# A change to a kernel

A Trainium2 kernel in raw Bass. Each change is traced through the code before it is run; then its result is given, and at the end why.

## The inputs

From the reference program:

~~~python
kernel_name = 'mk_adaln_d1_jaxref_r8_c681f4'
~~~

The reference program's inputs, by name, type and shape:

~~~text
L0_attn_x: float32 [8, 512, 128]
L0_attn_w_qkv: float32 [384, 128]
L0_attn_w_out: float32 [128, 128]
L0_attn_b_out: float32 [128]
L0_ffn_k0: bool [256, 512]
L0_ffn_k1: bool [512, 512]
L0_ffn_k2: bool [512, 128]
L0_ffn_s0: float32 []
L0_ffn_s1: float32 []
L0_ffn_s2: float32 []
L0_c: float32 [8, 128]
L0_wmod: float32 [128, 768]
~~~

## The kernel

This version passes the check below. Parts that the changes do not touch are left out, as marked.

~~~python
from contextlib import ExitStack
import numpy as np
import concourse.bass as bass
from concourse import mybir
F32 = mybir.dt.float32
F32R = mybir.dt.float32r
U8 = mybir.dt.uint8
ALU = mybir.AluOpType
ACT = mybir.ActivationFunctionType
RSQRT = ACT.Abs_reciprocal_sqrt
AX_X = mybir.AxisListType.X
P = 128
B = 8
S = 512
D = 128
H = 16
HD = D // H
QUAD = 4
NQ = H // QUAD
TB = S // P
HALF = 2 * S
F = 512
KC = F // P
PARTS = 2
EPS = 1e-5
SCALE = HD ** -0.5
C_HI = -1634.0 / 1024.0
C_LO = -3091.0 / 2.0 ** 23
ROOT = 1.0 + C_HI + C_LO
SQ_SHIFT = -1.5 * ROOT
CUB_ADD = 3.0 + 0.75 * ROOT * ROOT
R_PROD = 4 * HD
R_MAX = R_PROD
R_CON = R_MAX + 2
ROWS = 64
PLACES_Q = ((0, 2), (1, 3))
PLACES_K = ((0, 1), (2, 3))
FIRST_UNITS = 12
GROUPS = B * H
RING = 4
AHEAD = 7
BEHIND = 2
AV_BEHIND = 5
LOADS = 4
FIRST = -1
CHUNKS = 4
assert CHUNKS == KC == TB
MAIN = [
    ("hT", 1, [(0, "c", 4)]), ("q", 1, [(0, "d", 4)]), ("k", 1, [(1, "d", 4)]),
    ("l1_0", -2, [(2, "c", 1), (2, "d", 1), (3, "c", 1), (3, "d", 1)]),
    ("l1_1", -2, [(4, "c", 1), (4, "d", 1), (5, "c", 1), (5, "d", 1)]),
    ("l1_2", -2, [(6, "c", 1), (6, "d", 1), (7, "c", 1), (7, "d", 1)]),
# ... lines 53 to 56 left out
    ("l0_0", -1, [(14, "c", 4)]), ("l0_1", -1, [(14, "d", 4)]),
    ("l0_2", -1, [(15, "c", 4)]), ("l0_3", -1, [(15, "d", 4)]),
]
MISC = {b: MAIN for b in range(FIRST, B - 1)}
MISC[B - 1] = [
    ("l1_0", -2, [(0, "c", 1), (0, "d", 1), (1, "c", 1), (1, "d", 1)]),
    ("l1_1", -2, [(2, "c", 1), (2, "d", 1), (3, "c", 1), (3, "d", 1)]),
    ("l1_2", -2, [(4, "c", 1), (4, "d", 1), (5, "c", 1), (5, "d", 1)]),
    ("l1_3", -2, [(6, "c", 1), (6, "d", 1), (7, "c", 1), (7, "d", 1)]),
    ("x1", -1, [(8, "c", 4)]),
    ("y", -2, [(9, "c", 1), (9, "d", 1), (10, "c", 1), (10, "d", 1)]),
    ("h2T", -1, [(11, "d", 4)]),
    ("l0_0", -1, [(12, "c", 4)]), ("l0_1", -1, [(12, "d", 4)]),
    ("l0_2", -1, [(13, "c", 4)]), ("l0_3", -1, [(13, "d", 4)]),
    ("l1_0", -1, [(14, "c", 1), (14, "d", 1), (15, "c", 1), (15, "d", 1)]),
]
MISC[B] = [
    ("l1_1", -2, [(0, "c", 4)]), ("l1_2", -2, [(2, "c", 2), (4, "d", 2)]), ("l1_3", -2, [(5, "c", 4)]),
    ("x1", -1, [(8, "a", 4)]), ("y", -2, [(8, "c", 4)]), ("h2T", -1, [(11, "c", 4)]),
    ("l0_0", -1, [(12, "a", 4)]), ("l0_1", -1, [(12, "c", 4)]),
    ("l0_2", -1, [(13, "a", 4)]), ("l0_3", -1, [(13, "c", 4)]),
# ... lines 78 to 83 left out
BY_DVE = ("x1", "y")
MAIN_AT = {"xbg": 6, "wog": 5, "den_sq": 6, "den_inv": 7, "att": 7, "st2": 9, "mv2": 10, "rs2": 11, "x1n": 11,
           "w2g": 8, "st1": 6, "mv1": 7, "rs1": 9, "xn": 10}
AT = {b: MAIN_AT for b in range(FIRST, B)}
AT[B - 1] = MAIN_AT | {"w2g": 4, "mv2": 9, "rs2": 10, "x1n": 10}
AT[B] = MAIN_AT | {"w2g": 2, "st2": 8, "mv2": 8, "rs2": 9, "x1n": 9}
AT[B + 1] = MAIN_AT | {"w2g": 0}
TAIL = ("att", "x1n")
def live(beta):
    return 0 <= beta < B
def group(m):
    i = m % QUAD
    return m // H, m % H // QUAD, i % 2, i // 2 * 2
def logits_at(m, u):
    i = m % QUAD
    return m // H, m % H // QUAD, i // 2, i % 2 * 2 + u
def adaln_block(nc, x, w_qkv, w_out, b_out, k0, k1, k2, s0, s1, s2, c, wmod, out):
    x_t = x.rearrange("b (t p) d -> p (b t) d", p=P)
    parts_q = nc.dram_tensor("parts_q", (NQ, 2, HD, 4, 2, S), F32, kind="Internal").ap()
    parts_k = nc.dram_tensor("parts_k", (NQ, 2, HD, 4, 2, S), F32, kind="Internal").ap()
    gate_rows = nc.dram_tensor("gate_rows", (B, 3 * D), F32, kind="Internal").ap()
    out_t = out.rearrange("b (t p) d -> p (b t) d", p=P)
    with ExitStack() as ctx:
        def sb(name, shape, dt=F32):
            return ctx.enter_context(nc.sbuf_tensor(name, shape, dt))
        def sem(name):
            return ctx.enter_context(nc.semaphore(name))
        Z = ctx.enter_context(nc.psum_tensor("Z", [P, 2, HALF], F32))
        SA = ctx.enter_context(nc.psum_tensor("SA", [P, 2, S], F32))
        OP = ctx.enter_context(nc.psum_tensor("OP", [P, S], F32))
        MB = ctx.enter_context(nc.psum_tensor("MB", [P, S], F32))
        QH = sb("QH", [P, 2 * NQ, S], F32R)
        KH = sb("KH", [P, 2 * NQ, S], F32R)
        QL = sb("QL", [P, 2 * NQ, S], F32R)
# ... lines 118 to 122 left out
        SQ = sb("SQ", [P, PARTS, S], F32R)
        SK = sb("SK", [P, PARTS, S], F32R)
        mx = sb("mx", [P, 2, QUAD * TB])
        mp = sb("mp", [QUAD * TB, 2, PARTS, P], F32R)
        OT = sb("OT", [P, 2, S])
        nd = sb("nd", [P, 2, S])
        num, den = nd[:, 0, :], nd[:, 1, :]
        xa = sb("xa", [P, TB, D])
        xn = sb("xn", [P, TB, D])
        hT = sb("hT", [P, S])
# ... lines 133 to 137 left out
        x1 = sb("x1", [P, TB, D])
        x1k = sb("x1k", [P, TB, D])
        x1n = sb("x1n", [P, TB, D])
        h2T = sb("h2T", [P, S])
# ... lines 142 to 150 left out
        ident = sb("ident", [P, P])
# ... lines 152 to 154 left out
        mv1 = sb("mv1", [P, TB, 2])
        rs1 = sb("rs1", [P, TB])
        st2 = sb("st2", [P, TB, 6])
        mv2 = sb("mv2", [P, TB, 2])
        rs2 = sb("rs2", [P, TB])
        shift = sb("shift", [P, 1])
        eps4 = sb("eps4", [P, TB])
        half4 = sb("half4", [P, TB])
        stage = prob[:, 0, :]
# ... lines 164 to 196 left out
        s_gate = sem("s_gate")
# ... lines 198 to 204 left out
        s_wog = sem("s_wog")
        s_w2g = sem("s_w2g")
        s_hi = sem("s_hi")
        s_parts = {n: sem("s_parts_" + n) for n in "qk"}
        s_z = sem("s_z")
        s_sq = sem("s_sq")
        s_cv = sem("s_cv")
        s_fp = sem("s_fp")
        s_p = sem("s_p")
        s_pv = sem("s_pv")
        s_a = sem("s_a")
        s_mx = sem("s_mx")
        s_mt = sem("s_mt")
        s_mh = sem("s_mh")
        s_mp = sem("s_mp")
        s_con = sem("s_con")
        s_rows = sem("s_rows")
        s_mrow = [sem(f"s_mrow{g}") for g in range(NQ)]
        s_qk = [sem(f"s_qk{g}") for g in range(NQ)]
# ... lines 224 to 229 left out
        s_made = {m[0]: sem("made_" + m[0]) for m in MAIN}
        s_taken = {m[0]: sem("taken_" + m[0]) for m in MAIN}
# ... lines 232 to 235 left out
        s_rs1 = sem("s_rs1")
        s_ve1 = sem("s_ve1")
        s_ve2 = sem("s_ve2")
        s_xn = sem("s_xn")
        s_st2 = sem("s_st2")
        s_mv2 = sem("s_mv2")
        s_rs2 = sem("s_rs2")
        s_x1n = sem("s_x1n")
        s_x1k = sem("s_x1k")
        s_dsq = sem("s_dsq")
        s_dinv = sem("s_dinv")
        s_att = sem("s_att")
        s_out = sem("s_out")
        def need(eng, s, n):
            if n > 0:
                eng.wait_ge(s, n)
        order = [(b, i) for b in range(FIRST, B + 2) for i, m in enumerate(MISC[b]) if live(b + m[1])]
        late = [(b, i) for b, i in order if b >= B]
        banks = [MB[:, :], SA[:, 0, :], SA[:, 1, :]]
        def bank_of(b, i):
            if b == FIRST and MISC[b][i][0] == "k":
                return SA[:, 0, :], None
            if (b, i) in late:
                k = late.index((b, i))
                if 0 < k < len(banks):
                    return banks[k], None
                if k:
                    return banks[k % len(banks)], late[k - len(banks)]
            at = order.index((b, i)) - 1
            if at >= 0 and order[at][0] == FIRST and MISC[FIRST][order[at][1]][0] == "k":
                at -= 1
            return MB[:, :], order[at] if at >= 0 else None
        def unit_bank(m, u):
            k = 2 * m + u
            return Z[:, k % 3 - 1, :].rearrange("p (e s) -> p e s", e=2) if k < FIRST_UNITS and k % 3 else SA
        def unit_before(m, u):
            k = 2 * m + u
            return 2 * (k - 2) if k <= FIRST_UNITS else 2 * k
        def alone(m):
            return m % QUAD == 0 and 2 * m >= FIRST_UNITS
        def steps(body):
            for s in range(FIRST * H, (B + 2) * H):
                body(s)
        def at(s, name, beta_off, b, n):
            return AT[b][name] == n and live(b + beta_off)
        block = ctx.enter_context(nc.Block())
        def write_parts(eng, name, beta):
            src, dst, places = (SQ, parts_q, PLACES_Q) if name == "q" else (SK, parts_k, PLACES_K)
            for a in range(PARTS):
                if a == 0:
                    eng.wait_ge(s_hi, 2 * beta + "qk".index(name) + 1)
                else:
                    eng.wait_ge(s_taken[name], beta + 1)
                for place in places[a]:
                    to = dst[:, :, :, place].rearrange("g e d r s -> (g e d) r s")
                    eng.dma_start(to, src[:, a, :].bitcast(F32)).then_inc(s_parts[name], 16)
        def read_parts(eng, to, of, g, s_done):
            for e in range(2):
                eng.dma_start(to[ROWS * e:ROWS * e + R_PROD, 2 * g:2 * g + 2, :].bitcast(F32),
                              of[g, e].rearrange("d c r s -> (d c) (r s)")).then_inc(s_done[g], 16)
        def pe_setup(pe):
            pe.wait_ge(s_id, 2)
            pe.wait_ge(s_silu, 3)
            nc.tensor.transpose(MB[:, 0:B], c_sil, ident[0:B, 0:B]).then_inc(s_csT, 1)
            pe.wait_ge(ld_w, 3 * 16)
            for i in range(4):
                mm = nc.tensor.transpose(SA[:, 0, i * D:(i + 1) * D], w_rows[:, i, :], ident[:, :])
            mm.then_inc(s_wT, 1)
            pe.wait_ge(s_csil, 1)
            for n, i in enumerate((0, 1, 3, 4)):
                mm = nc.tensor.matmul(MB[:, 64 + n * B:64 + (n + 1) * B], wm[:, i * D:(i + 1) * D], csil,
                                 start=True, stop=True)
            mm.then_inc(s_modp, 1)
            pe.wait_ge(s_mod, 1)
            pe.wait_ge(s_wcp, 1)
        def pe_gates(pe):
            for n, i in enumerate((2, 5)):
                mm = nc.tensor.matmul(SA[0:B, 1, n * D:(n + 1) * D], csil, wm[:, i * D:(i + 1) * D],
                                      start=True, stop=True)
            mm.then_inc(s_gatep, 1)
        def misc_product(pe, b, i, chunks):
# ... lines 317 to 360 left out
            elif name == "y":
                if first:
                    pe.wait_ge(s_w2g, beta + 1)
                    for m in range(KC):
                        pe.wait_ge(s_taken[f"l1_{m}"], beta + 1)
                for t in chunks:
                    for kc in range(KC):
                        mm = nc.tensor.matmul(bank4[:, t, :], hid[1][:, kc, t * P:(t + 1) * P], W2G[:, kc, :],
                                              start=(kc == 0), stop=(kc == KC - 1))
            if last:
                mm.then_inc(s_made[name], 1)
        def pe_step(pe, s):
            b, n = s // H, s % H
            def misc(place):
                for i, (_, off, pieces) in enumerate(MISC[b]):
                    done = 0
                    for step, where, count in pieces:
                        if (step, where) == (n, place) and live(b + off):
                            misc_product(pe, b, i, range(done, done + count))
                        done += count
            def scores(m, h):
                if not 0 <= m < GROUPS:
                    return
                beta, g, r, tb = group(m)
                if m % QUAD == 0 and h == 0:
                    pe.wait_ge(s_qh[g], (beta + 1) * 2 * 16)
                    pe.wait_ge(s_mrow[g], (beta + 1) * 2 * PARTS * 16)
                if m == 0:
                    if h == 0:
                        pe.wait_ge(s_rows, 2 * 16)
                    pe.wait_ge(s_mx, 2 * FIRST_UNITS - 2 + 2 * h)
                else:
                    pe.wait_ge(s_cv, 2 * (m - 1) + h + 1)
                keys = slice((tb + h) * P, (tb + h + 1) * P)
                for e in range(2):
                    rows = slice(ROWS * e, ROWS * (e + 1))
                    mm = nc.tensor.matmul(Z[:, h, e * S:(e + 1) * S], KH[rows, 2 * g + r, keys], QH[rows, 2 * g + r, :],
                                          start=True, stop=True)
                mm.then_inc(s_z, 1)
            def logits(m, u, heads):
                if not 0 <= m < GROUPS:
                    return
                beta, g, r, qt = logits_at(m, u)
                if heads[0] == 0:
                    if m == 0 and u == 0:
                        pe.wait_ge(s_gate, 1)
                    if m % QUAD == 0 and u == 0:
                        pe.wait_ge(s_qk[g], (beta + 1) * LOADS * 16)
                    need(pe, s_mx, unit_before(m, u))
                    if m % QUAD == 0 and u == 1 and not alone(m):
                        need(pe, s_mp, m // QUAD)
                else:
                    need(pe, s_mp, m // QUAD)
                for e in heads:
                    rows = slice(ROWS * e, ROWS * (e + 1))
                    nc.tensor.matmul(unit_bank(m, u)[:, e, :], QL[rows, 2 * g + r, qt * P:(qt + 1) * P],
                                     KH[rows, 2 * g + r, :], start=True, stop=True).then_inc(s_a, 1)
            def maxima_across(m):
                if 0 <= m < GROUPS and m % QUAD == QUAD - 1:
                    pe.wait_ge(s_mx, 4 * (m + 1))
                    nc.tensor.transpose(SA[0:QUAD * TB, 1, 0:P], mx[:, m // QUAD % 2, :], ident[:, :]).then_inc(s_mt, 1)
            def with_v(s):
                quad, tb = (s - AV_BEHIND) // QUAD, (s - AV_BEHIND) % QUAD
                if not 0 <= quad < B * NQ:
                    return
                g = quad % NQ
                if tb % 2 == 0:
                    pe.wait_ge(s_p, QUAD * quad + tb + 2)
                if tb == 0:
                    pe.wait_ge(s_vq, quad + 1)
                    need(pe, s_ot, quad)
                for j in range(QUAD):
                    hh = QUAD * g + j
                    slot = prob[:, tb // 2 * 2 + j // 2, :].rearrange("p (h e q) -> p h e q", h=2, e=2)
                    mm = nc.tensor.matmul(OP[32 * j:32 * j + 2 * HD, :], Vq[:, tb, hh, :, :].rearrange("p d a -> p (d a)"),
                                          slot[:, tb % 2, j % 2, :],
                                          start=(tb == 0), stop=(tb == TB - 1), skip_group_check=True)
                mm.then_inc(s_pv, 1)
            m = s + AHEAD
            scores(s + 1, 0)
            if alone(m):
                logits(m, 0, (1,))
            misc("a")
            logits(m, 1, (0, 1))
            with_v(s)
            scores(s + 1, 1)
            misc("c")
            maxima_across(m)
            logits(m + 1, 0, (0,) if alone(m + 1) else (0, 1))
            misc("d")
            if b == FIRST and n == 1:
                pe_gates(pe)
        @block.tensor
        def _(pe):
            pe_setup(pe)
            steps(lambda s: pe_step(pe, s))
        def act_setup(act):
            nc.scalar.preload_act_table_set("natural_log_exp_and_others")
            act.wait_ge(ld_c, 16)
            nc.scalar.activation(c_exp, c_rows, ACT.Exp, scale=-1.0).then_inc(s_cexp, 1)
            nc.scalar.preload_act_table_set("abs_reciprocal_sqrt_and_small")
            act.wait_ge(s_shift, 1)
            act.wait_ge(s_mod, 3)
        def act_step(act, s):
            b, n = s // H, s % H
            def square_of(m, h):
                if 0 <= m < GROUPS:
                    i = 2 * m + h
                    act.wait_ge(s_z, i + 1)
                    need(act, s_cv, i - 1)
                    nc.scalar.activation(sq[:, h, :], Z[:, h, :], ACT.Square, bias=shift[:, 0:1]).then_inc(s_sq, 1)
            def prob_of(m):
                if 0 <= m < GROUPS:
                    act.wait_ge(s_fp, m + 1)
                    if m == 0:
                        act.wait_ge(s_wts, 2)
                        act.wait_ge(s_W0, 2)
                        act.wait_ge(s_gw, 16)
                    if m >= RING:
                        act.wait_ge(s_pv, QUAD * ((m - RING) // QUAD) + 2 * (m % QUAD // 2 + 1))
                    nc.scalar.activation(prob[:, m % RING, :], cub[:, m % RING].rearrange("p a n -> p (a n)"), RSQRT)\
                        .then_inc(s_p, 1)
            def take(place):
                for i, (name, off, pieces) in enumerate(MISC[b]):
                    beta = b + off
                    if pieces[-1][:2] == (n, place) and live(beta) and name not in BY_DVE:
                        bank = bank_of(b, i)[0]
                        act.wait_ge(s_made[name], beta + 1)
                        if name == "hT":
                            need(act, s_made["v"], beta)
                            nc.scalar.activation(hT[:, :], bank, ACT.Identity, scale=mod[:, 1, beta:beta + 1],
                                                 bias=mod[:, 0, beta:beta + 1]).then_inc(s_taken["hT"], 1)
                        elif name in "qk":
                            dst = SQ if name == "q" else SK
                            need(act, s_parts[name], beta * 4 * 16)
                            nc.scalar.activation(dst[:, 0, :], bank, ACT.Copy, scale=SCALE if name == "q" else 1.0)\
                                .then_inc(s_hi, 1)
                        elif name == "v":
                            need(act, s_vq, NQ * beta)
                            nc.scalar.activation(Vn[:, :, :, :].rearrange("p t h d -> p (t h d)"), bank, ACT.Copy)\
                                .then_inc(s_taken["v"], 1)
                        elif name == "h2T":
                            need(act, s_made["l0_3"], beta)
                            nc.scalar.activation(h2T[:, :], bank, ACT.Identity, scale=mod[:, 3, beta:beta + 1],
                                                 bias=mod[:, 2, beta:beta + 1]).then_inc(s_taken["h2T"], 1)
                        else:
                            layer, j = int(name[1]), int(name[3])
                            if j == 0:
                                need(act, s_made["y" if layer else "l1_3"], beta)
                            nc.scalar.activation(hid[layer][:, j, :], bank, ACT.Relu, scale=sv[:, layer:layer + 1])\
                                .then_inc(s_taken[name], 1)
            def take_numerators(s):
                quad, tb = (s - AV_BEHIND) // QUAD, (s - AV_BEHIND) % QUAD
                if 0 <= quad < B * NQ and tb == TB - 1:
                    act.wait_ge(s_pv, QUAD * (quad + 1))
                    need(act, s_gat[quad % 2], quad // 2 * QUAD * 16)
                    nc.scalar.activation(OT[:, quad % 2, :], OP[:, :], ACT.Copy).then_inc(s_ot, 1)
            square_of(s + 1, 0)
            take("a")
# ... lines 520 to 537 left out
        def _(act):
            act_setup(act)
            steps(lambda s: act_step(act, s))
# ... lines 541 to 580 left out
        def dve_gates(dve):
# ... lines 582 to 597 left out
            nc.vector.tensor_scalar(g_row[:, 2 * D:3 * D], g_sign[:, D:2 * D], sv[0:B, 2:3], None, ALU.mult)\
                .then_inc(s_gate, 1)
            nc.vector.tensor_scalar(sv[:, 0:2], sv[:, 0:2], 2.0, None, ALU.mult).then_inc(s_sv, 1)
            nc.vector.memset(OP[:, :], 0.0)
            dve.wait_ge(s_sv, 1)
            dve.wait_ge(ld_k, 3 * 16)
            nc.vector.tensor_tensor(W0[:, :], k0u[:, 0, :], k0u[:, 1, :], ALU.subtract).then_inc(s_W0, 1)
            dve.wait_ge(s_W0, 1)
            nc.vector.tensor_scalar(W0[:, :], W0[:, :], 2.0, None, ALU.mult).then_inc(s_W0, 1)
        def dve_step(dve, s):
            b, n = s // H, s % H
            def cubic(m, h):
                if 0 <= m < GROUPS:
                    dve.wait_ge(s_sq, 2 * m + h + 1)
                    need(dve, s_p, m + 1 - RING)
                    if m == 0 and h == 0:
                        dve.wait_ge(s_rows, 2 * 16)
                    nc.vector.scalar_tensor_tensor(cub[:, m % RING, h, :], sq[:, h, :], CUB_ADD, Z[:, h, :],
                                                   ALU.add, ALU.mult).then_inc(s_cv, 1)
            def maxima(m, u, heads):
                if not 0 <= m < GROUPS:
                    return
                _, _, r, qt = logits_at(m, u)
                dve.wait_ge(s_a, 4 * m + 2 * u + heads[-1] + 1)
                if m % QUAD == 0 and u == 0:
                    need(dve, s_mt, m // QUAD - 1)
                to = mx[:, m // QUAD % 2, :].rearrange("p (e c) -> p e c", e=2)[:, heads[0]:heads[-1] + 1, TB * r + qt]
                nc.vector.tensor_reduce(to, unit_bank(m, u)[:, heads[0]:heads[-1] + 1, :], AX_X, ALU.max)\
                    .then_inc(s_mx, len(heads))
            def take_maxima(m):
                if not (0 < m <= GROUPS and m % QUAD == 0):
                    return
                quad = m // QUAD - 1
                i = quad % 2
                dve.wait_ge(s_mt, quad + 1)
                if quad >= 2:
                    dve.wait_ge(s_mrow[(quad - 2) % NQ], ((quad - 2) // NQ + 1) * 2 * PARTS * 16)
                nc.vector.tensor_scalar(mp[:, i, 0, :], SA[0:QUAD * TB, 1, 0:P], -1.0, None, ALU.mult).then_inc(s_mh, 1)
                dve.wait_ge(s_mh, quad + 1)
                nc.vector.scalar_tensor_tensor(mp[:, i, 1, :], SA[0:QUAD * TB, 1, 0:P], -1.0,
                                               mp[:, i, 0, :].bitcast(F32), ALU.mult, ALU.subtract).then_inc(s_mp, 1)
            def split(b, n):
                for i, (name, off, pieces) in enumerate(MISC[b]):
                    beta = b + off
                    if name in "qk" and (pieces[-1][0] + 1) % H == n and live(beta):
                        src = SQ if name == "q" else SK
                        dve.wait_ge(s_hi, 2 * beta + "qk".index(name) + 1)
                        nc.vector.scalar_tensor_tensor(src[:, 1, :], bank_of(b, i)[0], SCALE if name == "q" else 1.0,
                                                       src[:, 0, :].bitcast(F32), ALU.mult, ALU.subtract)\
                            .then_inc(s_taken[name], 1)
            def take(b, n, places):
                for i, (name, off, pieces) in enumerate(MISC[b]):
                    beta = b + off
                    if not (name in BY_DVE and pieces[-1][0] == n and pieces[-1][1] in places and live(beta)):
                        continue
                    bank4 = bank_of(b, i)[0].rearrange("p (t d) -> p t d", t=TB)
                    dve.wait_ge(s_made[name], beta + 1)
                    if name == "x1":
                        dve.wait_ge(s_xbg, beta + 1)
                        need(dve, s_x1k, beta)
                        need(dve, s_x1n, beta)
                        nc.vector.tensor_tensor(x1[:, :, :], bank4, xb[:, :, :], ALU.add).then_inc(s_taken["x1"], 1)
                    else:
                        need(dve, s_x1k, beta + 1)
                        need(dve, s_out, 16 * beta)
                        nc.vector.tensor_tensor(y[:, :, :], bank4, x1k[:, :, :], ALU.add).then_inc(s_taken["y"], 1)
            def misc():
                if at(s, "st1", 2, b, n):
                    dve.wait_ge(s_xa, 16 * (b + 3))
                    for t in range(TB):
                        bn = nc.vector.bn_stats(st1[:, t, :], xa[:, t, :])
                    bn.then_inc(s_st1, 1)
                if at(s, "mv1", 2, b, n):
                    dve.wait_ge(s_st1, b + 3)
                    need(dve, s_xn, b + 2)
                    for t in range(TB):
                        bn = nc.vector.bn_aggr(mv1[:, t, :], st1[:, t, :])
                    bn.then_inc(s_mv1, 1)
                if at(s, "st2", -1, b, n):
                    dve.wait_ge(s_taken["x1"], b)
                    for t in range(TB):
                        bn = nc.vector.bn_stats(st2[:, t, :], x1[:, t, :])
                    bn.then_inc(s_st2, 1)
                if at(s, "mv2", -1, b, n):
                    dve.wait_ge(s_st2, b)
                    need(dve, s_x1n, b - 1)
                    for t in range(TB):
                        bn = nc.vector.bn_aggr(mv2[:, t, :], st2[:, t, :])
                    bn.then_inc(s_mv2, 1)
                if b == B and at(s, "att", -1, b, n):
                    dve.wait_ge(s_dinv, b)
                    nc.vector.tensor_tensor(num, num, den, ALU.mult).then_inc(s_att, 1)
                if b == B and at(s, "x1n", -1, b, n):
                    dve.wait_ge(s_rs2, b)
                    need(dve, s_made["h2T"], b - 1)
                    for t in range(TB):
                        last = nc.vector.tensor_scalar(x1n[:, t, :], x1[:, t, :], mv2[:, t, 0:1], rs2[:, t:t + 1],
                                                       ALU.subtract, ALU.mult)
                    last.then_inc(s_x1n, 1)
            m = s + AHEAD
            cubic(s, 0)
            take_maxima(m)
            if alone(m):
                maxima(m, 0, (0,))
                maxima(m, 0, (1,))
            else:
                maxima(m, 0, (0, 1))
            split(b, n)
            if s > FIRST * H:
                take((s - 1) // H, (s - 1) % H, "cd")
            cubic(s, 1)
            maxima(m, 1, (0, 1))
            take(b, n, "a")
            misc()
            if b == FIRST and n == 3:
                dve_gates(dve)
        @block.vector
        def _(dve):
            dve_setup(dve)
            steps(lambda s: dve_step(dve, s))
        def root_of(pool, beta, mv, rs, s_ve, s_done):
            nc.gpsimd.tensor_tensor(rs[:, :], mv[:, :, 1], eps4[:, :], ALU.add).then_inc(s_ve, 1)
            pool.wait_ge(s_ve, beta + 1)
            nc.gpsimd.tensor_tensor(rs[:, :], rs[:, :], half4[:, :], ALU.pow).then_inc(s_done, 1)
        def pool_setup(pool):
            nc.gpsimd.memset(ident[:, :], 0.0).then_inc(s_id, 1)
            pool.wait_ge(s_id, 1)
            nc.gpsimd.affine_select(out=ident[:, :], in_=ident[:, :], compare_op=ALU.not_equal, fill=1.0, base=0,
                                    pattern=[[-1, P]], channel_multiplier=1).then_inc(s_id, 1)
            nc.gpsimd.memset(const_q, C_LO).then_inc(s_con, 1)
            pool.wait_ge(s_con, 1)
            nc.gpsimd.memset(const_q[0:2 * NQ], C_HI).then_inc(s_con, 1)
            pool.wait_ge(s_shift, 1)
            pool.wait_ge(s_mv1, 1)
            root_of(pool, 0, mv1, rs1, s_ve1, s_rs1)
            nc.gpsimd.memset(Vq[:, :, :, :, :], 1.0).then_inc(s_one, 1)
            pool.wait_ge(ld_k, 3 * 16)
            nc.gpsimd.tensor_scalar(W1[:, :, :], k1u, 2.0, -1.0, ALU.mult, ALU.add).then_inc(s_wts, 1)
            nc.gpsimd.tensor_scalar(W2[:, :, :], k2u, 2.0, -1.0, ALU.mult, ALU.add).then_inc(s_wts, 1)
            nc.gpsimd.memset(QL[:, :, :].bitcast(F32), 0.0).then_inc(s_one, 1)
            nc.gpsimd.memset(QH[:, :, :].bitcast(F32), 0.0).then_inc(s_one, 1)
        def pool_step(pool, s):
            b, n = s // H, s % H
            def square_of(m):
                if 0 <= m < GROUPS:
                    pool.wait_ge(s_cv, 2 * (m + 1))
                    ff = cub[:, m % RING].rearrange("p a n -> p (a n)")
                    nc.gpsimd.tensor_tensor(ff, ff, ff, ALU.mult).then_inc(s_fp, 1)
            def normalise(beta, src, mv, rs, dst, s_rs, s_free, s_done):
                pool.wait_ge(s_rs, beta + 1)
                need(pool, s_free, beta)
                for t in range(TB):
                    last = nc.gpsimd.tensor_scalar(dst[:, t, :], src[:, t, :], mv[:, t, 0:1], rs[:, t:t + 1],
                                                   ALU.subtract, ALU.mult)
                last.then_inc(s_done, 1)
            def v_in(beta, g):
                if live(beta):
                    i = NQ * beta + g
                    pool.wait_ge(s_taken["v"], beta + 1)
                    need(pool, s_pv, QUAD * (i + 1 - NQ))
                    hs = slice(QUAD * g, QUAD * (g + 1))
                    nc.gpsimd.tensor_copy(Vq[:, :, hs, :, 0], Vn[:, :, hs, :]).then_inc(s_vq, 1)
            if n == 0 and live(b - 2):
                pool.wait_ge(s_taken["x1"], b - 1)
                need(pool, s_taken["y"], b - 2)
                nc.gpsimd.tensor_scalar(x1k[:, :, :], x1[:, :, :], 1.0, 0.0, ALU.mult, ALU.add).then_inc(s_x1k, 1)
            if n in (1, 5):
                v_in(b, 2 if n == 1 else 3)
            if n in (14, 15):
                v_in(b + 1, n - 14)
            if at(s, "wog", -1, b, n):
                pool.wait_ge(s_gA, 16 * b)
                need(pool, s_made["x1"], b - 1)
                nc.gpsimd.tensor_tensor(woG[:, :], wo[:, :], gA[:, 0:D], ALU.mult).then_inc(s_wog, 1)
            if at(s, "xbg", -1, b, n):
                pool.wait_ge(s_gA, 16 * b)
# ... lines 774 to 777 left out
            if b < B and at(s, "att", -1, b, n):
                pool.wait_ge(s_dinv, b)
                nc.gpsimd.tensor_tensor(num, num, den, ALU.mult).then_inc(s_att, 1)
            if at(s, "w2g", -2, b, n):
                pool.wait_ge(s_gB, 16 * (b - 1))
# ... lines 783 to 792 left out
                need(pool, s_x1n, b - 1)
                root_of(pool, b - 1, mv2, rs2, s_ve2, s_rs2)
            if at(s, "xn", 2, b, n):
                normalise(b + 2, xa, mv1, rs1, xn, s_rs1, s_made["hT"], s_xn)
            if b < B and at(s, "x1n", -1, b, n):
                normalise(b - 1, x1, mv2, rs2, x1n, s_rs2, s_made["h2T"], s_x1n)
            square_of(s)
        @block.gpsimd
        def _(pool):
            pool_setup(pool)
            steps(lambda s: pool_step(pool, s))
        def sp_setup(sp):
            sp.dma_start(xa[:, :, :], x_t[:, 0:TB, :]).then_inc(s_xa, 16)
            sp.dma_start(c_rows, c).then_inc(ld_c, 16)
            sp.dma_start(w_rows[:, 0:3, :], w_qkv.rearrange("(k p) d -> p k d", p=P)).then_inc(ld_w, 16)
            sp.dma_start(wm, wmod).then_inc(ld_w, 16)
            sp.dma_start(w_rows[:, 3, :], w_out).then_inc(ld_w, 16)
            for i, s in enumerate((s0, s1, s2)):
                sp.dma_start(sv[:, i:i + 1], s.partition_broadcast(P)).then_inc(ld_s, 16)
            sp.dma_start(bo8, b_out.partition_broadcast(B)).then_inc(ld_s, 16)
            sp.dma_start(k0u, k0.rearrange("(a p) n -> p a n", p=P)).then_inc(ld_k, 16)
            sp.dma_start(k1u, k1.rearrange("(a p) n -> p a n", p=P)).then_inc(ld_k, 16)
            sp.dma_start(k2u, k2.rearrange("(a p) n -> p a n", p=P)).then_inc(ld_k, 16)
        def sp_step(sp, s):
# ... lines 817 to 837 left out
            if (s + AHEAD + 4) % QUAD == 0 and 0 <= s + AHEAD + 4 < GROUPS:
# ... lines 839 to 851 left out
                if quad == 0:
                    sp.wait_ge(s_con, 2)
                    for e in range(2):
                        r = ROWS * e + R_CON
                        sp.dma_start(QH[r:r + 2, :, :].bitcast(F32), const_q).then_inc(s_rows, 16)
            if b == FIRST and n == 9:
                sp.wait_ge(s_gate, 6)
                sp.dma_start(gate_rows, g_row).then_inc(s_gw, 16)
            if (s + AHEAD - 4) % QUAD == 0 and 0 <= s + AHEAD - 4 < GROUPS:
                quad = (s + AHEAD - 4) // QUAD
                g = quad % NQ
                sp.wait_ge(s_mp, quad + 1)
                need(sp, s_z, 8 * (quad - NQ + 1))
                for e in range(2):
                    for a in range(PARTS):
                        r = ROWS * e + R_MAX + a
                        sp.dma_start(QH[r:r + 1, 2 * g:2 * g + 2, :].bitcast(F32), mp[2 * TB * e:2 * TB * (e + 1), quad % 2, a, :].bitcast(F32))\
                            .then_inc(s_mrow[g], 16)
            quad, tb = (s - 1 - AV_BEHIND) // QUAD, (s - 1 - AV_BEHIND) % QUAD
            if 0 <= quad < B * NQ and tb == TB - 1:
# ... lines 872 to 878 left out
            for name, off, pieces in MISC[b]:
                if name == "y" and live(b + off) and pieces[-1][0] + 1 == n:
                    sp.wait_ge(s_taken["y"], b + off + 1)
                    sp.dma_start(out_t[:, (b + off) * TB:(b + off + 1) * TB, :], y[:, :, :]).then_inc(s_out, 16)
        @block.sync
        def _(sp):
            sp_setup(sp)
            steps(lambda s: sp_step(sp, s))
            sp.wait_ge(s_out, 16 * B)
_INS = ["L0_attn_x", "L0_attn_w_qkv", "L0_attn_w_out", "L0_attn_b_out", "L0_ffn_k0", "L0_ffn_k1", "L0_ffn_k2",
        "L0_ffn_s0", "L0_ffn_s1", "L0_ffn_s2", "L0_c", "L0_wmod"]
def kernel(**inputs):
# ... lines 891 to 895 left out
    for name in _INS:
# ... lines 897 to 900 left out
        args.append(nc.dram_tensor(name, a.shape, mybir.dt.from_np(a.dtype), kind="ExternalInput").ap())
    out = nc.dram_tensor("out", (B, S, D), F32, kind="ExternalOutput").ap()
# ... lines 903 to 906 left out
~~~

## The check

Each version is built for the chip and then run in the instruction-level simulator with its race detector on. The run must end, and the outputs must be finite and agree with the reference within bounds. A version can fail by a data race, a semaphore race, a deadlock, NaN or inf, wrong values, a read of memory that it has not written, or a refusal by the build. The simulator fills memory that was never written with NaN and refuses most reads of bytes that still belong to an earlier tile.

## Change 1, to the kernel above

~~~diff
--- before.py
+++ after.py
@@ -42,11 +42,12 @@
 BEHIND = 2
 AV_BEHIND = 5
 LOADS = 4
+M_DMAS = 8
 FIRST = -1
 CHUNKS = 4
 assert CHUNKS == KC == TB
 MAIN = [
-    ("hT", 1, [(0, "c", 4)]), ("q", 1, [(0, "d", 4)]), ("k", 1, [(1, "d", 4)]),
+    ("hT", 1, [(0, "c", 4)]), ("q", 1, [(0, "d", 4)]), ("k", 1, [(1, "c", 4)]),
     ("l1_0", -2, [(2, "c", 1), (2, "d", 1), (3, "c", 1), (3, "d", 1)]),
     ("l1_1", -2, [(4, "c", 1), (4, "d", 1), (5, "c", 1), (5, "d", 1)]),
     ("l1_2", -2, [(6, "c", 1), (6, "d", 1), (7, "c", 1), (7, "d", 1)]),
@@ -57,21 +58,22 @@
     ("l0_0", -1, [(14, "c", 4)]), ("l0_1", -1, [(14, "d", 4)]),
     ("l0_2", -1, [(15, "c", 4)]), ("l0_3", -1, [(15, "d", 4)]),
 ]
-MISC = {b: MAIN for b in range(FIRST, B - 1)}
+MISC = {b: MAIN for b in range(B - 1)}
+MISC[FIRST] = [("hT", 1, [(0, "c", 4)]), ("q", 1, [(0, "d", 4)]), ("k", 1, [(1, "d", 4)]), ("v", 1, [(2, "c", 4)])]
 MISC[B - 1] = [
     ("l1_0", -2, [(0, "c", 1), (0, "d", 1), (1, "c", 1), (1, "d", 1)]),
     ("l1_1", -2, [(2, "c", 1), (2, "d", 1), (3, "c", 1), (3, "d", 1)]),
     ("l1_2", -2, [(4, "c", 1), (4, "d", 1), (5, "c", 1), (5, "d", 1)]),
     ("l1_3", -2, [(6, "c", 1), (6, "d", 1), (7, "c", 1), (7, "d", 1)]),
-    ("x1", -1, [(8, "c", 4)]),
-    ("y", -2, [(9, "c", 1), (9, "d", 1), (10, "c", 1), (10, "d", 1)]),
-    ("h2T", -1, [(11, "d", 4)]),
-    ("l0_0", -1, [(12, "c", 4)]), ("l0_1", -1, [(12, "d", 4)]),
-    ("l0_2", -1, [(13, "c", 4)]), ("l0_3", -1, [(13, "d", 4)]),
-    ("l1_0", -1, [(14, "c", 1), (14, "d", 1), (15, "c", 1), (15, "d", 1)]),
+    ("x1", -1, [(8, "a", 4)]),
+    ("y", -2, [(9, "a", 1), (9, "c", 1), (9, "d", 1), (10, "a", 1)]),
+    ("h2T", -1, [(10, "d", 4)]),
+    ("l0_0", -1, [(11, "c", 4)]), ("l0_1", -1, [(11, "d", 4)]),
+    ("l0_2", -1, [(12, "c", 4)]), ("l0_3", -1, [(12, "d", 4)]),
+    ("l1_0", -1, [(13, "c", 1), (13, "d", 1), (14, "c", 1), (14, "d", 1)]),
 ]
 MISC[B] = [
-    ("l1_1", -2, [(0, "c", 4)]), ("l1_2", -2, [(2, "c", 2), (4, "d", 2)]), ("l1_3", -2, [(5, "c", 4)]),
+    ("l1_1", -2, [(0, "c", 2), (1, "d", 2)]), ("l1_2", -2, [(4, "d", 4)]), ("l1_3", -2, [(5, "c", 4)]),
     ("x1", -1, [(8, "a", 4)]), ("y", -2, [(8, "c", 4)]), ("h2T", -1, [(11, "c", 4)]),
     ("l0_0", -1, [(12, "a", 4)]), ("l0_1", -1, [(12, "c", 4)]),
     ("l0_2", -1, [(13, "a", 4)]), ("l0_3", -1, [(13, "c", 4)]),
@@ -85,7 +87,7 @@
 MAIN_AT = {"xbg": 6, "wog": 5, "den_sq": 6, "den_inv": 7, "att": 7, "st2": 9, "mv2": 10, "rs2": 11, "x1n": 11,
            "w2g": 8, "st1": 6, "mv1": 7, "rs1": 9, "xn": 10}
 AT = {b: MAIN_AT for b in range(FIRST, B)}
-AT[B - 1] = MAIN_AT | {"w2g": 4, "mv2": 9, "rs2": 10, "x1n": 10}
+AT[B - 1] = MAIN_AT | {"w2g": 4, "st2": 8, "mv2": 8, "rs2": 9, "x1n": 9}
 AT[B] = MAIN_AT | {"w2g": 2, "st2": 8, "mv2": 8, "rs2": 9, "x1n": 9}
 AT[B + 1] = MAIN_AT | {"w2g": 0}
 TAIL = ("att", "x1n")
@@ -123,7 +125,8 @@
         SQ = sb("SQ", [P, PARTS, S], F32R)
         SK = sb("SK", [P, PARTS, S], F32R)
         mx = sb("mx", [P, 2, QUAD * TB])
-        mp = sb("mp", [QUAD * TB, 2, PARTS, P], F32R)
+        ms = sb("ms", [P, 2, 2, PARTS, QUAD * TB // 2], F32R)
+        mp = sb("mp", [P, 2, 2 * QUAD * TB])
         OT = sb("OT", [P, 2, S])
         nd = sb("nd", [P, 2, S])
         num, den = nd[:, 0, :], nd[:, 1, :]
@@ -157,6 +160,8 @@
         st2 = sb("st2", [P, TB, 6])
         mv2 = sb("mv2", [P, TB, 2])
         rs2 = sb("rs2", [P, TB])
+        nm1 = sb("nm1", [P, TB])
+        nm2 = sb("nm2", [P, TB])
         shift = sb("shift", [P, 1])
         eps4 = sb("eps4", [P, TB])
         half4 = sb("half4", [P, TB])
@@ -205,6 +210,7 @@
         s_wog = sem("s_wog")
         s_w2g = sem("s_w2g")
         s_hi = sem("s_hi")
+        s_lo = sem("s_lo")
         s_parts = {n: sem("s_parts_" + n) for n in "qk"}
         s_z = sem("s_z")
         s_sq = sem("s_sq")
@@ -214,8 +220,8 @@
         s_pv = sem("s_pv")
         s_a = sem("s_a")
         s_mx = sem("s_mx")
-        s_mt = sem("s_mt")
         s_mh = sem("s_mh")
+        s_ml = sem("s_ml")
         s_mp = sem("s_mp")
         s_con = sem("s_con")
         s_rows = sem("s_rows")
@@ -240,6 +246,8 @@
         s_st2 = sem("s_st2")
         s_mv2 = sem("s_mv2")
         s_rs2 = sem("s_rs2")
+        s_nm1 = sem("s_nm1")
+        s_nm2 = sem("s_nm2")
         s_x1n = sem("s_x1n")
         s_x1k = sem("s_x1k")
         s_dsq = sem("s_dsq")
@@ -270,9 +278,7 @@
             return Z[:, k % 3 - 1, :].rearrange("p (e s) -> p e s", e=2) if k < FIRST_UNITS and k % 3 else SA
         def unit_before(m, u):
             k = 2 * m + u
-            return 2 * (k - 2) if k <= FIRST_UNITS else 2 * k
-        def alone(m):
-            return m % QUAD == 0 and 2 * m >= FIRST_UNITS
+            return k - 2 if k <= FIRST_UNITS else k
         def steps(body):
             for s in range(FIRST * H, (B + 2) * H):
                 body(s)
@@ -285,7 +291,7 @@
                 if a == 0:
                     eng.wait_ge(s_hi, 2 * beta + "qk".index(name) + 1)
                 else:
-                    eng.wait_ge(s_taken[name], beta + 1)
+                    eng.wait_ge(s_lo, 2 * beta + "qk".index(name) + 1)
                 for place in places[a]:
                     to = dst[:, :, :, place].rearrange("g e d r s -> (g e d) r s")
                     eng.dma_start(to, src[:, a, :].bitcast(F32)).then_inc(s_parts[name], 16)
@@ -384,11 +390,11 @@
                 beta, g, r, tb = group(m)
                 if m % QUAD == 0 and h == 0:
                     pe.wait_ge(s_qh[g], (beta + 1) * 2 * 16)
-                    pe.wait_ge(s_mrow[g], (beta + 1) * 2 * PARTS * 16)
+                    pe.wait_ge(s_mrow[g], (beta + 1) * M_DMAS * 16)
                 if m == 0:
                     if h == 0:
                         pe.wait_ge(s_rows, 2 * 16)
-                    pe.wait_ge(s_mx, 2 * FIRST_UNITS - 2 + 2 * h)
+                    pe.wait_ge(s_mx, FIRST_UNITS - 1 + h)
                 else:
                     pe.wait_ge(s_cv, 2 * (m - 1) + h + 1)
                 keys = slice((tb + h) * P, (tb + h + 1) * P)
@@ -397,28 +403,20 @@
                     mm = nc.tensor.matmul(Z[:, h, e * S:(e + 1) * S], KH[rows, 2 * g + r, keys], QH[rows, 2 * g + r, :],
                                           start=True, stop=True)
                 mm.then_inc(s_z, 1)
-            def logits(m, u, heads):
+            def logits(m, u):
                 if not 0 <= m < GROUPS:
                     return
                 beta, g, r, qt = logits_at(m, u)
-                if heads[0] == 0:
-                    if m == 0 and u == 0:
-                        pe.wait_ge(s_gate, 1)
-                    if m % QUAD == 0 and u == 0:
-                        pe.wait_ge(s_qk[g], (beta + 1) * LOADS * 16)
-                    need(pe, s_mx, unit_before(m, u))
-                    if m % QUAD == 0 and u == 1 and not alone(m):
-                        need(pe, s_mp, m // QUAD)
-                else:
-                    need(pe, s_mp, m // QUAD)
-                for e in heads:
+                if m == 0 and u == 0:
+                    pe.wait_ge(s_gate, 1)
+                if m % QUAD == 0 and u == 0:
+                    pe.wait_ge(s_qk[g], (beta + 1) * LOADS * 16)
+                need(pe, s_mx, unit_before(m, u))
+                for e in range(2):
                     rows = slice(ROWS * e, ROWS * (e + 1))
-                    nc.tensor.matmul(unit_bank(m, u)[:, e, :], QL[rows, 2 * g + r, qt * P:(qt + 1) * P],
-                                     KH[rows, 2 * g + r, :], start=True, stop=True).then_inc(s_a, 1)
-            def maxima_across(m):
-                if 0 <= m < GROUPS and m % QUAD == QUAD - 1:
-                    pe.wait_ge(s_mx, 4 * (m + 1))
-                    nc.tensor.transpose(SA[0:QUAD * TB, 1, 0:P], mx[:, m // QUAD % 2, :], ident[:, :]).then_inc(s_mt, 1)
+                    mm = nc.tensor.matmul(unit_bank(m, u)[:, e, :], QL[rows, 2 * g + r, qt * P:(qt + 1) * P],
+                                          KH[rows, 2 * g + r, :], start=True, stop=True)
+                mm.then_inc(s_a, 1)
             def with_v(s):
                 quad, tb = (s - AV_BEHIND) // QUAD, (s - AV_BEHIND) % QUAD
                 if not 0 <= quad < B * NQ:
@@ -438,15 +436,12 @@
                 mm.then_inc(s_pv, 1)
             m = s + AHEAD
             scores(s + 1, 0)
-            if alone(m):
-                logits(m, 0, (1,))
             misc("a")
-            logits(m, 1, (0, 1))
+            logits(m, 1)
             with_v(s)
             scores(s + 1, 1)
             misc("c")
-            maxima_across(m)
-            logits(m + 1, 0, (0,) if alone(m + 1) else (0, 1))
+            logits(m + 1, 0)
             misc("d")
             if b == FIRST and n == 1:
                 pe_gates(pe)
@@ -493,8 +488,12 @@
                         elif name in "qk":
                             dst = SQ if name == "q" else SK
                             need(act, s_parts[name], beta * 4 * 16)
-                            nc.scalar.activation(dst[:, 0, :], bank, ACT.Copy, scale=SCALE if name == "q" else 1.0)\
-                                .then_inc(s_hi, 1)
+                            scale = SCALE if name == "q" else 1.0
+                            if beta == 0:
+                                nc.scalar.activation(dst[:, 0, :], bank, ACT.Copy, scale=scale).then_inc(s_hi, 1)
+                            else:
+                                nc.scalar.activation(dst[:, 1, :].bitcast(F32), bank, ACT.Copy, scale=scale)\
+                                    .then_inc(s_taken[name], 1)
                         elif name == "v":
                             need(act, s_vq, NQ * beta)
                             nc.scalar.activation(Vn[:, :, :, :].rearrange("p t h d -> p (t h d)"), bank, ACT.Copy)\
@@ -614,37 +613,41 @@
                         dve.wait_ge(s_rows, 2 * 16)
                     nc.vector.scalar_tensor_tensor(cub[:, m % RING, h, :], sq[:, h, :], CUB_ADD, Z[:, h, :],
                                                    ALU.add, ALU.mult).then_inc(s_cv, 1)
-            def maxima(m, u, heads):
+            def maxima(m, u):
                 if not 0 <= m < GROUPS:
                     return
                 _, _, r, qt = logits_at(m, u)
-                dve.wait_ge(s_a, 4 * m + 2 * u + heads[-1] + 1)
-                if m % QUAD == 0 and u == 0:
-                    need(dve, s_mt, m // QUAD - 1)
-                to = mx[:, m // QUAD % 2, :].rearrange("p (e c) -> p e c", e=2)[:, heads[0]:heads[-1] + 1, TB * r + qt]
-                nc.vector.tensor_reduce(to, unit_bank(m, u)[:, heads[0]:heads[-1] + 1, :], AX_X, ALU.max)\
-                    .then_inc(s_mx, len(heads))
-            def take_maxima(m):
+                dve.wait_ge(s_a, 2 * m + u + 1)
+                to = mx[:, m // QUAD % 2, :].rearrange("p (e c) -> p e c", e=2)[:, :, TB * r + qt]
+                nc.vector.tensor_reduce(to, unit_bank(m, u)[:, :, :], AX_X, ALU.max).then_inc(s_mx, 1)
+            def of_maxima(m, stage):
                 if not (0 < m <= GROUPS and m % QUAD == 0):
                     return
                 quad = m // QUAD - 1
                 i = quad % 2
-                dve.wait_ge(s_mt, quad + 1)
-                if quad >= 2:
-                    dve.wait_ge(s_mrow[(quad - 2) % NQ], ((quad - 2) // NQ + 1) * 2 * PARTS * 16)
-                nc.vector.tensor_scalar(mp[:, i, 0, :], SA[0:QUAD * TB, 1, 0:P], -1.0, None, ALU.mult).then_inc(s_mh, 1)
-                dve.wait_ge(s_mh, quad + 1)
-                nc.vector.scalar_tensor_tensor(mp[:, i, 1, :], SA[0:QUAD * TB, 1, 0:P], -1.0,
-                                               mp[:, i, 0, :].bitcast(F32), ALU.mult, ALU.subtract).then_inc(s_mp, 1)
+                raw = mx[:, i, :].rearrange("p (e c) -> p e c", e=2)
+                if stage == 0:
+                    dve.wait_ge(s_mx, 2 * m)
+                    nc.vector.tensor_scalar(ms[:, i, :, 0, :], raw, -1.0, None, ALU.mult).then_inc(s_mh, 1)
+                elif stage == 1:
+                    dve.wait_ge(s_mh, quad + 1)
+                    nc.vector.scalar_tensor_tensor(ms[:, i, :, 1, :], raw, -1.0, ms[:, i, :, 0, :].bitcast(F32),
+                                                   ALU.mult, ALU.subtract).then_inc(s_ml, 1)
+                else:
+                    dve.wait_ge(s_ml, quad + 1)
+                    if quad >= 2:
+                        dve.wait_ge(s_mrow[(quad - 2) % NQ], ((quad - 2) // NQ + 1) * M_DMAS * 16)
+                    nc.vector.transpose(mp[:, i, :], ms[:, i].rearrange("p e a c -> p (e a c)").bitcast(F32))\
+                        .then_inc(s_mp, 1)
             def split(b, n):
                 for i, (name, off, pieces) in enumerate(MISC[b]):
-                    beta = b + off
-                    if name in "qk" and (pieces[-1][0] + 1) % H == n and live(beta):
+                    if name in "qk" and b + off == 0 and pieces[-1][0] + 1 == n:
                         src = SQ if name == "q" else SK
-                        dve.wait_ge(s_hi, 2 * beta + "qk".index(name) + 1)
+                        dve.wait_ge(s_hi, "qk".index(name) + 1)
                         nc.vector.scalar_tensor_tensor(src[:, 1, :], bank_of(b, i)[0], SCALE if name == "q" else 1.0,
                                                        src[:, 0, :].bitcast(F32), ALU.mult, ALU.subtract)\
-                            .then_inc(s_taken[name], 1)
+                            .then_inc(s_lo, 1)
+                        nc.vector.sem_inc(s_taken[name], 1)
             def take(b, n, places):
                 for i, (name, off, pieces) in enumerate(MISC[b]):
                     beta = b + off
@@ -696,17 +699,15 @@
                     last.then_inc(s_x1n, 1)
             m = s + AHEAD
             cubic(s, 0)
-            take_maxima(m)
-            if alone(m):
-                maxima(m, 0, (0,))
-                maxima(m, 0, (1,))
-            else:
-                maxima(m, 0, (0, 1))
+            of_maxima(m, 0)
+            maxima(m, 0)
+            of_maxima(m, 1)
             split(b, n)
             if s > FIRST * H:
                 take((s - 1) // H, (s - 1) % H, "cd")
             cubic(s, 1)
-            maxima(m, 1, (0, 1))
+            of_maxima(m, 2)
+            maxima(m, 1)
             take(b, n, "a")
             misc()
             if b == FIRST and n == 3:
@@ -743,13 +744,28 @@
                     pool.wait_ge(s_cv, 2 * (m + 1))
                     ff = cub[:, m % RING].rearrange("p a n -> p (a n)")
                     nc.gpsimd.tensor_tensor(ff, ff, ff, ALU.mult).then_inc(s_fp, 1)
-            def normalise(beta, src, mv, rs, dst, s_rs, s_free, s_done):
+            def normalise(beta, src, mv, rs, nm, dst, s_rs, s_free, s_nm, s_done):
                 pool.wait_ge(s_rs, beta + 1)
+                nc.gpsimd.tensor_tensor(nm[:, :], mv[:, :, 0], rs[:, :], ALU.mult).then_inc(s_nm, 1)
+                pool.wait_ge(s_nm, 2 * beta + 1)
+                nc.gpsimd.tensor_scalar(nm[:, :], nm[:, :], -1.0, 0.0, ALU.mult, ALU.add).then_inc(s_nm, 1)
+                pool.wait_ge(s_nm, 2 * beta + 2)
                 need(pool, s_free, beta)
                 for t in range(TB):
-                    last = nc.gpsimd.tensor_scalar(dst[:, t, :], src[:, t, :], mv[:, t, 0:1], rs[:, t:t + 1],
-                                                   ALU.subtract, ALU.mult)
+                    last = nc.gpsimd.tensor_scalar(dst[:, t, :], src[:, t, :], rs[:, t:t + 1], nm[:, t:t + 1],
+                                                   ALU.mult, ALU.add)
                 last.then_inc(s_done, 1)
+            def parts_of(beta, name):
+                if beta >= B:
+                    return
+                src = SQ if name == "q" else SK
+                i = 2 * beta + "qk".index(name)
+                pool.wait_ge(s_taken[name], beta + 1)
+                nc.gpsimd.tensor_scalar(src[:, 0, :], src[:, 1, :].bitcast(F32), 1.0, 0.0, ALU.mult, ALU.add)\
+                    .then_inc(s_hi, 1)
+                pool.wait_ge(s_hi, i + 1)
+                nc.gpsimd.tensor_tensor(src[:, 1, :], src[:, 1, :].bitcast(F32), src[:, 0, :].bitcast(F32), ALU.subtract)\
+                    .then_inc(s_lo, 1)
             def v_in(beta, g):
                 if live(beta):
                     i = NQ * beta + g
@@ -761,8 +777,10 @@
                 pool.wait_ge(s_taken["x1"], b - 1)
                 need(pool, s_taken["y"], b - 2)
                 nc.gpsimd.tensor_scalar(x1k[:, :, :], x1[:, :, :], 1.0, 0.0, ALU.mult, ALU.add).then_inc(s_x1k, 1)
-            if n in (1, 5):
-                v_in(b, 2 if n == 1 else 3)
+            if n in (1, 2) and 0 <= b < B:
+                parts_of(b + 1, "qk"[n - 1])
+            if n in (3, 5):
+                v_in(b, 2 if n == 3 else 3)
             if n in (14, 15):
                 v_in(b + 1, n - 14)
             if at(s, "wog", -1, b, n):
@@ -793,9 +811,9 @@
                 need(pool, s_x1n, b - 1)
                 root_of(pool, b - 1, mv2, rs2, s_ve2, s_rs2)
             if at(s, "xn", 2, b, n):
-                normalise(b + 2, xa, mv1, rs1, xn, s_rs1, s_made["hT"], s_xn)
+                normalise(b + 2, xa, mv1, rs1, nm1, xn, s_rs1, s_made["hT"], s_nm1, s_xn)
             if b < B and at(s, "x1n", -1, b, n):
-                normalise(b - 1, x1, mv2, rs2, x1n, s_rs2, s_made["h2T"], s_x1n)
+                normalise(b - 1, x1, mv2, rs2, nm2, x1n, s_rs2, s_made["h2T"], s_nm2, s_x1n)
             square_of(s)
         @block.gpsimd
         def _(pool):
@@ -862,10 +880,12 @@
                 g = quad % NQ
                 sp.wait_ge(s_mp, quad + 1)
                 need(sp, s_z, 8 * (quad - NQ + 1))
+                rows_g = QH[:, 2 * g:2 * g + 2, :].rearrange("p r (t k i) -> p r t k i", t=TB, k=P // 32)
                 for e in range(2):
-                    for a in range(PARTS):
-                        r = ROWS * e + R_MAX + a
-                        sp.dma_start(QH[r:r + 1, 2 * g:2 * g + 2, :].bitcast(F32), mp[2 * TB * e:2 * TB * (e + 1), quad % 2, a, :].bitcast(F32))\
+                    r = ROWS * e + R_MAX
+                    for k in range(P // 32):
+                        of = 32 * k + QUAD * TB * e
+                        sp.dma_start(rows_g[r:r + PARTS, :, :, k, :].bitcast(F32), mp[of:of + QUAD * TB, quad % 2, :])\
                             .then_inc(s_mrow[g], 16)
             quad, tb = (s - 1 - AV_BEHIND) // QUAD, (s - 1 - AV_BEHIND) % QUAD
             if 0 <= quad < B * NQ and tb == TB - 1:
~~~

### Trace

1. The hunks in order.
   - `M_DMAS = 8`. In `MAIN`, k moves to (1,"c"). `MISC[FIRST]` becomes its own list. The `MISC[B-1]` and `MISC[B]` placements and `AT[B-1]` move.
   - Buffers: `ms` [128,2,2,2,8] F32R, `mp` now [128,2,32] F32, and `nm1`, `nm2` [128,4].
   - Semaphores: new `s_lo`, `s_ml`, `s_nm1`, `s_nm2`; `s_mt` is gone.
   - `unit_before`, `logits` and `maxima` count whole units. `alone` and `maxima_across` go.
   - `write_parts` waits on `s_lo`.
   - ACT copies q and k raw into part 1 for beta >= 1. DVE `split` serves beta 0 only, with a `sem_inc`.
   - `of_maxima` has three stages on DVE, ending in a transpose.
   - Pool gains `parts_of`. `normalise` takes `nm` and `s_nm`. `v_in` moves from n=1 to n=3.
   - SP sends the maxima rows in eight DMAs.

2. Unit counts. `s_a` and `s_mx` now rise by one per unit. For k <= 12 the wait is `k - 2`. Unit 3 returns to SA after unit 0 and needs 1, so unit 0 has been read. Unit 12 needs 10, which covers unit 9. From k=13 the wait is k, so the only SA pair is free. `scores(0,0)` waits `FIRST_UNITS - 1 + h` = 11, which covers unit 10 in `Z[:,0]`; h=1 waits 12, which covers unit 11 in `Z[:,1]`. These counts agree.

3. Does dropping the `s_mt` waits leave `mx` unprotected? At m=4 (s=-3), stage 0 waits `s_mx >= 8`, that is units 0 to 7, and reads slot 0, while `maxima(4,0)` writes slot 1. Slot 0 is written again at m=8, after stages 0 and 1 in the same DVE queue, and stage 2 had waited `s_ml`. At m=128 the wait is 256, the last unit. Closed by `dve.wait_ge(s_ml, quad + 1)`.

4. Transpose and DMA. The input is 2*2*8 = 32 columns over 128 partitions. VectorE transposes 32x32 blocks, as the Trainium skill states on its VectorE page. So `mp[32k + 16e + 8a + c, q]` holds query 32k+q of column c. The DMA takes 16 partitions from 32k+16e, by 32, which is 512 elements. The destination is [2,2,4,32], also 512, in the order a, r, t, i, with c = 4r+t. The orders match. There are 2*4 = 8 DMAs per quad, so 128 increments, equal to `M_DMAS * 16`. Reuse of `mp` waits `s_mrow` of quad-2.

5. Late banks. At b=B, `l1_2` writes `SA[:,0]` with no predecessor. Are the last maxima reads ordered before it? `scores(124,0)` waits `s_mrow[3]`, which follows `s_mp` = 32, which follows stage 0's `s_mx >= 256`. PE meets that wait at s=123, before s=128. Closed.

6. Parts of q and k. For beta 1, ACT waits `s_parts` 64, writes part 1 and increments `s_taken`. Pool at b=0, n=1 waits `s_taken["q"] >= 2`, writes part 0 (`s_hi` 2 to 3, wait 3), then part 1 (`s_lo` 2 to 3). The two beta-0 counts come from ACT on `s_hi` and DVE on `s_lo`. The counts fit.

7. `nc.vector.sem_inc(s_taken[name], 1)` follows the subtract that reads the bank, with no wait on `s_lo` between. The Trainium skill's PSUM page says an increment made by a sequencer-only instruction is not a completion signal of earlier engine work. The next product in MB (v, at step 2) would have q as its predecessor through `bank_of`. Its wait is in lines of misc_product that are left out, and how the builder lowers `sem_inc` is not shown. This stays a possible race.

8. `MISC[B-1]`. x1 at (8,"a") is taken by DVE at the end of step 8, then st2 and mv2 run in `misc()`. Pool does rs2 and x1n at 9, h2T is at (10,"d"). att on Pool is at 7. y ends at (10,"a") and SP stores it at 11. The dependences run forward.

9. `normalise` and its counts. The new lines are `nc.gpsimd.tensor_tensor(nm[:, :], mv[:, :, 0], rs[:, :], ALU.mult).then_inc(s_nm, 1)`, then `pool.wait_ge(s_nm, 2 * beta + 1)`, a second increment, then `2 * beta + 2`. This scheme requires the first call on each semaphore to have beta 0.

10. First call with `s_nm2`: `at(s, "x1n", -1, b, n)` needs `live(b - 1)`, so b=1 and beta=0. The semaphore goes 0 to 1, wait 1; then 2, wait 2. The next beta, 1, goes to 3 and 4. On Pool b reaches B-1, so beta reaches 6, with 13 and 14. Sound.

11. First call with `s_nm1`: `at(s, "xn", 2, b, n)` passes beta = b+2. `steps` begins at `FIRST * H` = -16, so the smallest b is -1 and the first beta is 1, at n=10 (s=-6). The product raises `s_nm1` from 0 to 1, and the next line waits for 2*1+1 = 3. The second increment stands behind this wait on the same queue.

12. Could another line supply the two missing counts? `pool_setup` is printed whole: it runs `root_of(pool, 0, mv1, rs1, ...)` and no `normalise`, so beta 0's `xn` is made elsewhere. `s_nm1` is a name born in this diff, and the diff shows every added line, so unchanged left-out lines of dve_setup, act_step or pool_step cannot increment it. Its only uses are its definition and the one `xn` call. A hidden third `normalise` call with the old argument list would not fit the new signature. Nothing closes the suspicion.

13. Consequence. Pool stops at s=-6 for ever. `square_of` on Pool never runs for m=0, so `s_fp` stays 0. `s_xn` for beta 1 never comes. The final `sp.wait_ge(s_out, 16 * B)` cannot be met.

14. Ranking. The hang in step 11 occurs on every schedule. The unfenced `sem_inc` of step 7 is earlier in program time but only possible, as it depends on lowering and timing not shown. The forecast is a deadlock on `s_nm1`, with 1 reached and 3 awaited.

Verdict before the run: it deadlocks (chance of passing: 3 in 100).

### Result

The version failed with a data race.

~~~text
PsumBankConflict: PSUM bank conflict (core 0): PE WRITE(MB) and the earlier DVE READ(MB) both use PSUM bank 7, partitions 0-31, and nothing orders them: the earlier instruction is DVE instruction #30 and engine PE is only synchronized with DVE instructions through #28.
Prior Instruction I-4745 : DVE TensorScalarPtr wait:S[s_hi]>=1 out=[dt.float32r@SQ_set+512:[[1024, 128], [1, 512]]] in=[dt.float32@MB_set:[[512, 128], [1, 512]], 0.3535533905932738, dt.float32@SQ_set:[[1024, 128], [1, 512]]] op0=AluOpType.mult reverse0=False op1=AluOpType.subtract reverse1=False apply_transpose=False is_tensor_scalar_addr=False is_scalar_tensor_tensor=True is_tensor_tensor_scan=False negate_second_output=False  update:S[s_lo]++1
Current Instruction I-80 :  PE Matmult wait:S[taken_q]>=1 out=[dt.float32@MB_set:[[512, 128], [1, 128]]] in=[dt.float32@wv_set:[[128, 128], [1, 128]], dt.float32@hT_set:[[512, 128], [1, 128]]] start_tensor_calc=True stop_tensor_calc=True tile_size=(128, 128) tile_position=(0, 0) 
~~~

## Trying a fix

Step 7 found this fault: DVE #30 still reads MB and raises `s_lo`, while I-80 waits only for `taken_q` ≥ 1, raised by the bare `sem_inc`. That increment needs a preceding `s_lo` wait. Step 11's impossible `s_nm1` count, 3 against 1, needs rebasing too.

~~~diff
--- before.py
+++ after.py
@@ -648,4 +648,5 @@
                                                        src[:, 0, :].bitcast(F32), ALU.mult, ALU.subtract)\
                             .then_inc(s_lo, 1)
+                        dve.wait_ge(s_lo, "qk".index(name) + 1)
                         nc.vector.sem_inc(s_taken[name], 1)
             def take(b, n, places):
@@ -748,7 +749,8 @@
                 pool.wait_ge(s_rs, beta + 1)
                 nc.gpsimd.tensor_tensor(nm[:, :], mv[:, :, 0], rs[:, :], ALU.mult).then_inc(s_nm, 1)
-                pool.wait_ge(s_nm, 2 * beta + 1)
+                i = 2 * (beta - 1 if s_nm is s_nm1 else beta)
+                pool.wait_ge(s_nm, i + 1)
                 nc.gpsimd.tensor_scalar(nm[:, :], nm[:, :], -1.0, 0.0, ALU.mult, ALU.add).then_inc(s_nm, 1)
-                pool.wait_ge(s_nm, 2 * beta + 2)
+                pool.wait_ge(s_nm, i + 2)
                 need(pool, s_free, beta)
                 for t in range(TB):
~~~

The subtract completes before `s_taken` rises: `s_lo` is 1 for q and 2 for k, so the PE write follows the bank read. The first `s_nm1` waits become 1 and 2 at beta 1, while `s_nm2` keeps its counts from beta 0. The added DVE wait depends only on the preceding subtract, so it closes no cycle. The remaining risk is a fault in later steps that the stop hid, perhaps resting on left-out lines; a pass is more likely than not. Chance of passing: 77 in 100.

The patched version passed the check.

The pass confirms that the two edits together suffice; the patched version was not run on a chip. The wait on `s_lo` cures the race and keeps the change whole. It gives up letting DVE run on past each beta-0 subtract, twice in all. Putting `.then_inc(s_taken[name], 1)` on the subtract in place of the increment of `s_lo`, having beta-0 `write_parts` wait on it and lowering the later waits on `s_lo` by two would avoid that. No run tested the `s_nm` hunks alone, so the pass does not prove the hang.

## Why change 1 failed

The Trainium skill's PSUM page gives the deciding rule: sem ops run on the sequencer, which waits only for dispatch, so such an increment is no completion signal. Before the change `.then_inc(s_taken[name], 1)` stood on the subtract itself and so marked the end of its read. By that page a chip is exposed too: a TensorE write meeting a VectorE read in one bank and quadrant raises `PSUM_COLLISION`. Whether the two overlap there was not run.

The trace in hindsight. Step 7 found the exact place, then called it "a possible race", and step 14 ranked it below the hang as depending "on lowering and timing not shown". Two things in reach would have reversed that. The page that step 7 cites classes sem ops as sequencer instructions. And the race detector judges ordering, so no bad timing is needed.

Step 14 even noted that the place comes earlier, but let the doubt outweigh it: v is issued at (2,"c") of `FIRST`, s=-14, while the stall of step 11 begins at s=-6, eight steps later.

The stall itself recounts correctly from the printed lines, but no run shows it. The patched version does not have it: its waits on `s_nm1` begin at 1 and 2, since `i` is 0 at the first call.

To carry over. When a change moves an increment that marks the end of an engine's access from the accessing instruction to a separate semaphore instruction, treat the access as unordered unless a wait on its completion or an explicit drain of that engine stands between or the increment sits on a drain. When two faults are found, compare the steps at which each is met before choosing the first failure.
